# A change to a kernel

A Trainium2 kernel in raw Bass. Each change is traced through the code before it is run; then its result is given, and at the end why.

## The inputs

The reference program's inputs, by name, type and shape:

~~~text
L0_attn_x: float32 [16, 512, 128]
L0_attn_Wq: float32 [128, 128]
L0_attn_Wk: float32 [128, 128]
L0_attn_Wv: float32 [128, 128]
L0_attn_Wo: float32 [128, 128]
L0_attn_W_down_kv: float32 [128, 32]
L0_attn_W_up_k: float32 [32, 128]
L0_attn_W_up_v: float32 [32, 128]
L0_ffn_wq: float32 [128, 128]
L0_ffn_wk: float32 [128, 128]
L0_ffn_wv: float32 [128, 128]
L0_ffn_wo: float32 [128, 128]
L0_ffn_w_router: float32 [128, 8]
L0_ffn_wg: float32 [8, 128, 384]
L0_ffn_wu: float32 [8, 128, 384]
L0_ffn_wd: float32 [8, 384, 128]
L0_ffn_g1: float32 [128]
L0_ffn_g2: float32 [128]
~~~

## The kernel

This version passes the check below. Parts that the changes do not touch are left out, as marked.

~~~python
from contextlib import ExitStack
import numpy as np
import concourse.bass as bass
from concourse import mybir
F32 = mybir.dt.float32
BF16 = mybir.dt.bfloat16
ALU = mybir.AluOpType
ACT = mybir.ActivationFunctionType
AX = mybir.AxisListType
P = 128
BATCH, SEQ, D = 16, 512, 128
HEADS, HD = 16, 8
QT = SEQ // P
LATENT = 32
EXPERTS, HIDDEN = 8, 384
# ... lines 16 to 19 left out
DECAYED, CAUSAL = 1, 2
NB = 2 * BATCH
# ... lines 22 to 44 stand in the diff
        return 16 * MAX_LOADS[DECAYED] * (s + 1)
    n = GROUPS * BATCH
    return 16 * (MAX_LOADS[DECAYED] * n + MAX_LOADS[CAUSAL] * (s - n + 1))
def prep_chain(p, kind):
    return 2 * p if kind == DECAYED else 2 * BATCH + 6 * (p - BATCH)
def wait(eng, sem, value):
    if isinstance(value, int) and value <= 0:
        return
    eng.wait_ge(sem, value)
def wait_apart(eng, passed, sem, value):
    wait(eng, sem, value)
    if not isinstance(value, int):
        eng.sem_inc(passed, 1)
# ... lines 58 to 82 left out
def attention_program(nc, t):
    ctx = ExitStack()
    with ctx:
        def sb(name, shape, dt=F32):
            return ctx.enter_context(nc.sbuf_tensor(name, shape, dt))
        def pb(name, shape, dt=F32):
# ... lines 89 to 96 stand in the diff
        decay = sb("decay", [P, 2 * SEQ - P])
# ... lines 98 to 102 left out
        ones3 = sb("ones3", [3, SEQ], BF16)
        zeros3 = sb("zeros3", [3, SEQ], BF16)
# ... lines 105 to 127 left out
        max_t = sb("max_t", [3 * HEADS_PER_GROUP, SEQ], BF16)
        inverse = sb("inverse", [P, UNITS])
        g1 = sb("g1", [P, 1])
        wq = {DECAYED: sb("wq_a", [P, D]), CAUSAL: sb("wq_f", [P, D])}
        wk = {DECAYED: sb("wk_a", [P, D]), CAUSAL: sb("wk_f", [P, D])}
        wv = {DECAYED: sb("wv_a", [P, D]), CAUSAL: sb("wv_f", [P, D])}
# ... lines 134 to 139 stand in the diff
        bank = pb("bank", [P, SEQ])
        bank_bf = bank[:, :].bitcast(BF16)
        sp_passed, dve_passed, pool_passed = sem("sp_passed"), sem("dve_passed"), sem("pool_passed")
# ... lines 143 to 148 left out
        ones_loaded = sem("ones_loaded")
# ... lines 150 to 164 left out
        rest_ready = sem("rest_ready")
# ... lines 166 to 172 stand in the diff
        maxt_made, maxt_taken = sem("maxt_made"), sem("maxt_taken")
        max_rows_loaded = sem("max_rows_loaded")
        b_scored, b_exped, b_masked = sem("b_scored"), sem("b_exped"), sem("b_masked")
        pv_done, pv_taken = sem("pv_done"), sem("pv_taken")
# ... lines 177 to 199 left out
        def _(sp):
            for dst, src in ((wk_in, t["Wk"]), (wv_in, t["Wv"]), (up_k, t["Up_k"]), (up_v, t["Up_v"]),
                             (down, t["Down"])):
                sp.dma_start(dst, src).then_inc(wkv_loaded, 16)
            for dst, src in CONSTS:
# ... lines 205 to 215 stand in the diff
                wait_apart(sp, sp_passed, maxt_taken, s + 1)
# ... lines 217 to 244 stand in the diff
                    wait_apart(sp, sp_passed, xn_ready, p)
                    wait_apart(sp, sp_passed, y_ready, b - 1)
                    if kn == CAUSAL:
                        wait_apart(sp, sp_passed, y_stored, 16 * (p - BATCH + 1))
                    src = t["x"][p] if kn == DECAYED else t["x1"][p - BATCH]
                    sp.dma_start(x_in[:, :, :], src.rearrange("(t p) d -> p t d", p=P)).then_inc(x_loaded, 16)
                if kn == CAUSAL and ka == DECAYED:
                    wait_apart(sp, sp_passed, k_taken, BATCH)
                    sp.dma_start(grow[:, :], t["cosines"]).then_inc(rope_loaded, 16)
# ... lines 254 to 265 stand in the diff
                    wait_apart(sp, sp_passed, y_ready, q)
                    if kp == CAUSAL:
                        wait_apart(sp, sp_passed, ln_stored, 16 * (q - BATCH + 1))
                    src = t["x"][q] if kp == DECAYED else t["ln_x1"][q - BATCH]
                    sp.dma_start(residual[:, :, :], src.rearrange("(t p) d -> p t d", p=P))\
# ... lines 271 to 283 stand in the diff
                    sp.dma_start(dst.rearrange("(t p) d -> p t d", p=P), y[:, :, :]).then_inc(y_stored, 16)
            run_stream(sp, body)
            wait_apart(sp, sp_passed, y_stored, 16 * NB)
            wait_apart(sp, sp_passed, ln_stored, 16 * BATCH)
        @block.tensor
        def _(pe):
# ... lines 290 to 296 left out
            pe.wait_ge(fold_taken, 3)
# ... lines 298 to 313 stand in the diff
                h, n = HEADS_PER_GROUP * g + j, 64 * b + UNITS * g + u
# ... lines 315 to 331 stand in the diff
                if m == 0:
                    pe.wait_ge(b_masked, 64 * b + UNITS * g + HEADS_PER_GROUP * (kt + 1))
                if kt == 0 and m == 0:
                    wait(pe, pv_taken, GROUPS * b + g)
                    pe.wait_ge(v_taken, b + 1)
                cut = P * (kt + 1)
                up = (P * kt, SEQ, cut if kind == DECAYED else 0)
                pieces = [up, (0, cut, 0)] if kind == DECAYED else [up]
                if m == len(pieces):
# ... lines 341 to 347 stand in the diff
                        probs[:, slot, at:at + end - first],
                        start=(kt == 0 and m == 0), stop=(kt == QT - 1 and m == len(pieces) - 1))
                if m == len(pieces) - 1:
                    last.then_inc(pv_done, 1)
            def body(b, par, ka, kp, kn):
                p, q = b + 1, b - 1
                free = [(ot_taken, 4 * b - 3) if kp else (v_taken, b + 1) if ka else (fold_taken, 4)]
                def take_bank(taken, value):
                    wait(pe, *free[0])
                    free[0] = (taken, value)
                for g in range(GROUPS):
# ... lines 359 to 365 stand in the diff
                            for qt in range(QT):
                                last = nc.tensor.transpose(
# ... lines 368 to 374 stand in the diff
                            for qt in range(QT):
# ... lines 376 to 382 stand in the diff
                            else:
                                pe.wait_ge(xr_ready, p - BATCH + 1)
                            src = xn if kn == DECAYED else xr
# ... lines 386 to 422 stand in the diff
                                last = nc.tensor.matmul(bank[:, P * qt:P * (qt + 1)], o_t[:, P * qt:P * (qt + 1)],
                                                        wo[kp][:, :], start=True, stop=True)
                            last.then_inc(y_made, 1)
                        if ka:
# ... lines 427 to 436 stand in the diff
            for n, (dst, src) in enumerate(((wkv_t, bank[:, 0:P]), (down_t, bank[0:LATENT, 0:P]),
                                            (wk[DECAYED][:, :], bank[:, 0:P]), (wv[DECAYED][:, :], bank[:, 0:P]))):
                act.wait_ge(fold_made, n + 1)
                nc.scalar.activation(dst, src, ACT.Copy).then_inc(fold_taken, 1)
            def body(b, par, ka, kp, kn):
                p, q = b + 1, b - 1
                for g in range(GROUPS):
# ... lines 444 to 450 stand in the diff
                              .then_inc(y_taken, 1)
                        if now:
                            nb, ng, _, kind = now
                            kt = u // HEADS_PER_GROUP
# ... lines 455 to 469 stand in the diff
                            if not (isinstance(mb, int) and s == 0):
                                kb = DECAYED if isinstance(mb, int) and s <= GROUPS * BATCH else kind
# ... lines 472 to 478 stand in the diff
                            if kn == DECAYED:
# ... lines 480 to 483 left out
                        if kn:
                            for i, (sg, su) in enumerate(SPLIT_AT[kn]):
                                n = tensors_before(p, kn) + i
                                if (g, u) == (sg, su):
                                    act.wait_ge(scaled_ready, n + 1)
                                    wait(act, parts_stored, 48 * tensors_before(p, kn))
                                    nc.scalar.activation(parts[:, i, 0, :], scaled[:, i, :], ACT.Copy)\
                                      .then_inc(part0_ready, 1)
                                if (g, u) == (sg, su + 2):
# ... lines 493 to 506 stand in the diff
            run_stream(act, body)
        @block.vector
        def _(dve):
            def link(n, ins):
# ... lines 511 to 517 stand in the diff
            link(4, nc.vector.tensor_copy(ident_bf[:, :], ident[:, :]))
            nc.vector.tensor_scalar(wq[DECAYED][:, :], wq[DECAYED][:, :],
                                    float(1.0 / (np.sqrt(np.float32(D)) + 1e-8)), None, ALU.mult)
            link(5, nc.vector.tensor_scalar(wq[CAUSAL][:, :], wq[CAUSAL][:, :], HD ** -0.5, None, ALU.mult))
            half = HD // 2
# ... lines 523 to 528 left out
            link(7, nc.vector.memset(values[0][:, :, :, :], 1.0))
            link(8, nc.vector.memset(values[1][:, :, :, :], 1.0))
            def body(b, par, ka, kp, kn):
                p, q = b + 1, b - 1
# ... lines 533 to 543 stand in the diff
                            nc.vector.tensor_tensor(scaled[:, 3, :], bank[:, :], grow[:, :], ALU.mult)\
# ... lines 545 to 551 stand in the diff
                            nc.vector.tensor_tensor(y[:, :, :].rearrange("p t d -> p (t d)"), bank[:, :],
                                                    residual[:, :, :].rearrange("p t d -> p (t d)"), ALU.add)\
                              .then_inc(y_taken, 1)
                        if ka:
                            j, qt = divmod(u, QT)
# ... lines 557 to 559 left out
                            wait_apart(dve, dve_passed, a_scored, 64 * b + UNITS * g + u + 1)
                            if ka == DECAYED:
                                table, op, keys = decay[:, SEQ - P - P * qt:2 * SEQ - P - P * qt], ALU.mult, SEQ
                            else:
                                keys = P * (qt + 1)
                                table, op = causal[:, SEQ - keys:SEQ], ALU.add
                            nc.vector.tensor_tensor_reduce(
                                out=junk[:, u % 2, 0:keys], in0=score_a[u % 2][:, 0:keys], in1=table, scale=1.0, scalar=NEG,
                                op0=op, op1=ALU.max, accum_out=maxima[:, g, qt, j:j + 1]).then_inc(a_maxed, 1)
                        if (g, u) == (0, 2) and kn:
# ... lines 570 to 574 left out
                            wait_apart(dve, dve_passed, chain_done, prep_chain(p, kn))
# ... lines 576 to 582 stand in the diff
                                wait(dve, ln_stored, 16 * (p - BATCH))
                                wait(dve, xr_ready, p - BATCH)
                            for i in range(QT):
# ... lines 586 to 592 stand in the diff
                            inv = inverse[:, :].rearrange("p (t j) -> p t j", t=QT)
                            nc.vector.reciprocal(inv, view[:, :, :, HD]).then_inc(inverse_ready, 1)
                            dve.wait_ge(inverse_ready, s + 1)
                            if before[1] == 0:
                                wait(dve, oo_made, before[0])
                            h = HEADS_PER_GROUP * before[1]
# ... lines 599 to 605 stand in the diff
                                nc.vector.tensor_tensor(scaled[:, 0, :], bank[:, :], grow[:, :], ALU.mult)\
# ... lines 607 to 611 left out
                            else:
                                if ka == DECAYED:
# ... lines 614 to 624 stand in the diff
                        if kn:
                            for i, (sg, su) in enumerate(SPLIT_AT[kn]):
                                if (g, u) == (sg, su + 1):
# ... lines 628 to 634 stand in the diff
                            last.then_inc(y_bn_done, 1)
                            wait_apart(dve, dve_passed, y_bn_done, q + 1)
# ... lines 637 to 643 stand in the diff
                                                               y_rstd[:, i:i + 1], ALU.subtract, ALU.mult)
                            last.then_inc(y_normed, 1)
                        if (g, u) == (3, 6) and kp == CAUSAL:
# ... lines 647 to 649 left out
        @block.gpsimd
# ... lines 651 to 664 stand in the diff
                                            pattern=[[-1, P]], channel_multiplier=1)
# ... lines 666 to 671 left out
            def split_maxima(grp):
# ... lines 673 to 675 left out
                part = [max_parts[:, :, i, :] for i in range(3)]
                wait_apart(pool, pool_passed, a_maxed, 64 * b + UNITS * (g + 1))
# ... lines 678 to 680 left out
                nc.gpsimd.tensor_copy(part[0], rest).then_inc(max_chain, 1)
                wait_apart(pool, pool_passed, max_chain, 5 * s + 2)
                nc.gpsimd.tensor_tensor(rest2, rest, part[0], ALU.subtract).then_inc(max_chain, 1)
                wait_apart(pool, pool_passed, max_chain, 5 * s + 3)
                nc.gpsimd.tensor_copy(part[1], rest2).then_inc(max_chain, 1)
                wait_apart(pool, pool_passed, max_chain, 5 * s + 4)
                nc.gpsimd.tensor_tensor(part[2], rest2, part[1], ALU.subtract).then_inc(max_chain, 1)
            def body(b, par, ka, kp, kn):
                p, q = b + 1, b - 1
                for g in range(GROUPS):
                    now = finishing(b, g, par, ka, kp)
                    maxed = scored(b, g, par, ka, kp)
                    if maxed:
                        split_maxima(maxed)
                    for u in range(UNITS):
                        if now:
                            mask(now, u)
                        if (g, u) == (0, 2) and kn:
# ... lines 699 to 706 left out
                            if kn == CAUSAL:
# ... lines 708 to 716 left out
# ... lines 717 to 734 stand in the diff
                        if kn:
                            for i, (sg, su) in enumerate(SPLIT_AT[kn]):
                                if (g, u) == (sg, su + 3):
# ... lines 738 to 751 stand in the diff
                              .then_inc(y_ready, 1)
            run_stream(pool, body)
def experts_program(nc, t):
    ctx = ExitStack()
    with ctx:
        def sb(name, shape, dt=F32):
            return ctx.enter_context(nc.sbuf_tensor(name, shape, dt))
        def pb(name, shape, dt=F32):
            return ctx.enter_context(nc.psum_tensor(name, shape, dt))
        def sem(name):
            return ctx.enter_context(nc.semaphore(name))
# ... lines 763 to 799 left out
        sp_passed, dve_passed, pool_passed = sem("sp_passed"), sem("dve_passed"), sem("pool_passed")
# ... lines 801 to 833 left out
        def _(sp):
# ... lines 835 to 843 left out
            def body(n, par, more):
                real = not (isinstance(n, int) and n < 0)
                if real:
                    wait_apart(sp, sp_passed, out_ready, n - 1)
                    wait_apart(sp, sp_passed, x1_loaded, 16 * n)
                    sp.dma_start(x1[par][:, :, :], rows(t["x1"], n)).then_inc(x1_loaded, 16)
                if more and real:
                    wait_apart(sp, sp_passed, down_taken, EXPERTS * n)
                    wait_apart(sp, sp_passed, h_loaded, 16 * (n + 1))
                    sp.dma_start(h_in[1 - par][:, :, :], rows(t["h"], n + 1)).then_inc(h_loaded, 16)
                if real:
                    wait_apart(sp, sp_passed, out_ready, n + 1)
                    sp.dma_start(rows(t["out"], n), acc[par][:, :, :]).then_inc(out_stored, 16)
            run_groups(sp, body)
            wait_apart(sp, sp_passed, out_stored, 16 * BATCH)
# ... lines 859 to 928 left out
        def _(dve):
            dve.wait_ge(weights_loaded, 16 * NW)
            def body(n, par, more):
                real = not (isinstance(n, int) and n < 0)
                def add_up(x):
                    m = EXPERTS * n + x
                    dve.wait_ge(down_made, m + 1)
                    if x == 0:
                        dve.wait_ge(route_b, ROUTE * (n + 1))
                        wait(dve, out_stored, 16 * (n - 1))
# ... lines 939 to 945 left out
                for x in range(EXPERTS):
# ... lines 947 to 963 left out
                    if x == 6 and more:
                        k = ROUTE * (n + 1)
                        dve.wait_ge(e_ready, n + 2)
                        wide = [P, QT, EXPERTS, EXPERTS]
# ... lines 968 to 993 left out
                    for c in range(HC):
# ... lines 995 to 997 left out
                        if c == 0:
                            wait(dve, down_made, EXPERTS * n + x - 1)
# ... lines 1000 to 1020 left out
        def _(pool):
            nc.gpsimd.memset(half[:, :], -0.5).then_inc(half_ready, 1)
            wait_apart(pool, pool_passed, half_ready, 1)
            def body(n, par, more):
# ... lines 1025 to 1040 left out
                if real:
# ... lines 1042 to 1047 left out
                    nc.gpsimd.tensor_tensor(acc[par][:, :, :], acc[par][:, :, :], x1[par][:, :, :], ALU.add)\
# ... lines 1049 to 1055 stand in the diff
    experts_program(nc, t)
# ... lines 1057 to 1092 left out
~~~

## The check

Each version is built for the chip and then run in the instruction-level simulator with its race detector on. The run must end, and the outputs must be finite and agree with the reference within bounds. A version can fail by a data race, a semaphore race, a deadlock, NaN or inf, wrong values, a read of memory that it has not written, or a refusal by the build. The simulator fills memory that was never written with NaN and refuses most reads of bytes that still belong to an earlier tile. The race detector takes semaphore waits and drains, with what follows from them, as order. Queue order serves between TensorE's matmuls and transposes, except in the row-tile case below; on another engine it does not order a compute instruction's write after an earlier compute instruction's read, whatever the distance. It also counts as data races, when nothing orders them, two engines on one PSUM bank and 32-partition quadrant, reads included; two matmuls from different row tiles of one tiling mode into one bank and quadrant; and two Pool instructions in which different Q7 cores both read or both write the same 16 partitions, the cores being counted from each operand's start partition. A wait on an engine's compute instruction covers its earlier compute instructions. Most reads of SBUF or PSUM bytes last written under another tensor's name are refused, padding included.

## Change 1, to the kernel above

~~~diff
--- before.py
+++ after.py
@@ -22,23 +22,20 @@
 HEADS_PER_GROUP = 4
 GROUPS = HEADS // HEADS_PER_GROUP
 UNITS = HEADS_PER_GROUP * QT
-PROBS = 8
-Q_RUNS = [(0, 3), (0, 2), (0, 1)]
-K_RUNS = [(0, 1), (0, 1), (0, 1), (1, 1), (1, 1), (2, 1)]
-TERM_ROWS = 6 * HD
+TERMS = 6
+Q_RUNS = [(0, 3, 0), (3, 5, 0), (5, 6, 0)]
+K_RUNS = [(0, 3, 0), (3, 5, 1), (5, 6, 2)]
+TERM_ROWS = TERMS * HD
 MAX_ROW = TERM_ROWS
 Q_UP, K_DOWN, Q_DOWN, K_UP = range(4)
 STACKS = {DECAYED: [Q_UP, Q_DOWN, K_DOWN, K_UP], CAUSAL: [Q_UP, K_DOWN]}
-SPLIT_AT = {DECAYED: [(1, 2), (1, 5), (1, 8), (1, 11)], CAUSAL: [(1, 3), (2, 0)]}
-LOADS = {DECAYED: 2 * (len(Q_RUNS) + len(K_RUNS)) + 1, CAUSAL: len(Q_RUNS) + len(K_RUNS) + 1}
+SPLIT_AT = {DECAYED: [(1, 2), (1, 5), (1, 8), (1, 11)], CAUSAL: [(1, 5), (2, 2)]}
+NEAR_LOADS = 3
+FAR_LOADS = 2
 MAX_LOADS = {DECAYED: 6, CAUSAL: 3}
 PREP_CHAIN = {DECAYED: 2, CAUSAL: 6}
 def tensors_before(p, kind):
     return 4 * p if kind == DECAYED else 4 * BATCH + 2 * (p - BATCH)
-def stack_loads(p, kind):
-    if kind == DECAYED:
-        return 16 * LOADS[DECAYED] * (p + 1)
-    return 16 * (LOADS[DECAYED] * BATCH + LOADS[CAUSAL] * (p - BATCH + 1))
 def max_loads(b, g, kind):
     s = GROUPS * b + g
     if kind == DECAYED:
@@ -89,8 +86,9 @@
             return ctx.enter_context(nc.psum_tensor(name, shape, dt))
         def sem(name):
             return ctx.enter_context(nc.semaphore(name))
-        stack = [sb(f"stack{i}", [P, 4, HEADS, SEQ], BF16) for i in range(2)]
-        probs = sb("probs", [P, PROBS, SEQ + P])
+        near = [sb(f"near{i}", [P, 2, HEADS, SEQ], BF16) for i in range(2)]
+        far = sb("far", [P, 2, HEADS, SEQ], BF16)
+        probs = sb("probs", [P, UNITS, SEQ + P])
         scaled = sb("scaled", [P, 4, SEQ])
         parts = sb("parts", [P, 4, 3, SEQ], BF16)
         values = [sb(f"values{i}", [P, QT, HEADS, HD + 1]) for i in range(2)]
@@ -134,6 +132,8 @@
         wo = {DECAYED: sb("wo_a", [P, D]), CAUSAL: sb("wo_f", [P, D])}
         wq_rot = sb("wq_rot", [P, HEADS, HD])
         wk_rot = sb("wk_rot", [P, HEADS, HD])
+        def stacked(par, k):
+            return near[par][:, k, :, :] if k < 2 else far[:, k - 2, :, :]
         score_a = [pb(f"score_a{i}", [P, SEQ]) for i in range(2)]
         score_b = [pb(f"score_b{i}", [P, 2 * SEQ]) for i in range(2)]
         heads_sum = pb("heads_sum", [P, SEQ])
@@ -166,7 +166,7 @@
         part1_ready = sem("part1_ready")
         part2_ready = sem("part2_ready")
         parts_stored = sem("parts_stored")
-        stacks_loaded = sem("stacks_loaded")
+        near_loaded, far_loaded = sem("near_loaded"), sem("far_loaded")
         ln_stored = sem("ln_stored")
         a_scored, a_maxed = sem("a_scored"), sem("a_maxed")
         max_chain = sem("max_chain")
@@ -205,11 +205,10 @@
                 sp.dma_start(dst[:, :], src).then_inc(consts_loaded, 16)
             wait_apart(sp, sp_passed, pool_setup, 2)
             wait_apart(sp, sp_passed, dve_setup, 2)
-            for i in range(2):
-                for k in (K_DOWN, K_UP):
-                    sp.dma_start(stack[i][MAX_ROW:MAX_ROW + 3, k, :, :],
-                                 ones3[:, :].unsqueeze(1).to_broadcast([3, HEADS, SEQ])).then_inc(ones_loaded, 16)
-            wait_apart(sp, sp_passed, ones_loaded, 64)
+            for keys in (stacked(0, K_DOWN), stacked(1, K_DOWN), stacked(0, K_UP)):
+                sp.dma_start(keys[MAX_ROW:MAX_ROW + 3, :, :],
+                             ones3[:, :].unsqueeze(1).to_broadcast([3, HEADS, SEQ])).then_inc(ones_loaded, 16)
+            wait_apart(sp, sp_passed, ones_loaded, 48)
             def load_max_rows(grp):
                 b, g, par, kind = grp
                 s = GROUPS * b + g
@@ -217,28 +216,33 @@
                 h = HEADS_PER_GROUP * g
                 for q in (Q_UP, Q_DOWN)[:1 if kind == CAUSAL else 2]:
                     for i in range(3):
-                        sp.dma_start(stack[par][MAX_ROW + i:MAX_ROW + i + 1, q, h:h + HEADS_PER_GROUP, :],
+                        sp.dma_start(stacked(par, q)[MAX_ROW + i:MAX_ROW + i + 1, h:h + HEADS_PER_GROUP, :],
                                      max_t[HEADS_PER_GROUP * i:HEADS_PER_GROUP * (i + 1), :])\
                           .then_inc(max_rows_loaded, 16)
-            def store_parts(p, kind, i):
-                n = tensors_before(p, kind) + i
-                wait_apart(sp, sp_passed, part2_ready, n + 1)
-                if kind == CAUSAL or not (isinstance(p, int) and p == 0):
-                    wait_apart(sp, sp_passed, stacks_loaded, stack_loads(p - 1, DECAYED if (isinstance(p, int) and p <= BATCH) else kind))
+            def store_parts(p, kind, par, i):
+                wait_apart(sp, sp_passed, part2_ready, tensors_before(p, kind) + i + 1)
                 k = STACKS[kind][i]
-                for j in range(3):
-                    sp.dma_start(t["scratch"][k, :, j, :, :], parts[:, i, j, :]).then_inc(parts_stored, 16)
-            def load_stacks(p, kind, par):
+                dst = t["scratch"][par, k].rearrange("h d n s -> (h d) n s")
+                for first, end, part in Q_RUNS if k in (Q_UP, Q_DOWN) else K_RUNS:
+                    n = end - first
+                    src = parts[:, i, 0:n, :] if k in (Q_UP, Q_DOWN) else \
+                        parts[:, i, part:part + 1, :].to_broadcast([P, n, SEQ])
+                    sp.dma_start(dst[:, first:end, :], src).then_inc(parts_stored, 16)
+            def load_stack(par, k, h0, h1, signal):
+                src = t["scratch"][par, k, h0:h1].rearrange("h d n s -> (d n) h s")
+                sp.dma_start(stacked(par, k)[0:TERM_ROWS, h0:h1, :], src).then_inc(signal, 16)
+            def load_near(p, kind, par):
                 wait_apart(sp, sp_passed, parts_stored, 48 * (tensors_before(p, kind) + len(STACKS[kind])))
                 wait_apart(sp, sp_passed, b_scored, 64 * (p - 1))
-                for k in STACKS[kind]:
-                    row = 0
-                    for first, n in (Q_RUNS if k in (Q_UP, Q_DOWN) else K_RUNS):
-                        src = t["scratch"][k, :, first:first + n, :, :].rearrange("h t d n -> (t d) h n")
-                        sp.dma_start(stack[par][row:row + HD * n, k, :, :], src).then_inc(stacks_loaded, 16)
-                        row += HD * n
-                sp.dma_start(stack[par][MAX_ROW:MAX_ROW + 3, Q_UP, :, :],
-                             zeros3[:, :].unsqueeze(1).to_broadcast([3, HEADS, SEQ])).then_inc(stacks_loaded, 16)
+                load_stack(par, Q_UP, 0, HEADS, near_loaded)
+                load_stack(par, K_DOWN, 0, HEADS, near_loaded)
+                sp.dma_start(stacked(par, Q_UP)[MAX_ROW:MAX_ROW + 3, :, :],
+                             zeros3[:, :].unsqueeze(1).to_broadcast([3, HEADS, SEQ])).then_inc(near_loaded, 16)
+            def load_far(b, g, par):
+                wait_apart(sp, sp_passed, b_scored, 64 * (b - 1) + UNITS * (g + 1))
+                h = HEADS_PER_GROUP * g
+                load_stack(par, Q_DOWN, h, h + HEADS_PER_GROUP, far_loaded)
+                load_stack(par, K_UP, h, h + HEADS_PER_GROUP, far_loaded)
             def body(b, par, ka, kp, kn):
                 p, q = b + 1, b - 1
                 if kn:
@@ -254,12 +258,16 @@
                     sp.dma_start(shrink[:, :], t["sines"]).then_inc(rope_loaded, 16)
                 if kp:
                     load_max_rows(scored(b, 0, par, ka, kp))
+                if ka == DECAYED:
+                    load_far(b, 1, par)
                 if kn == CAUSAL:
                     wait_apart(sp, sp_passed, xn_ready, p + 1)
                     sp.dma_start(t["ln_x1"][p - BATCH].rearrange("(t p) d -> p t d", p=P), xn[:, :, :])\
                       .then_inc(ln_stored, 16)
                 if ka:
                     load_max_rows(scored(b, 1, par, ka, kp))
+                if ka == DECAYED:
+                    load_far(b, 2, par)
                 if kp:
                     if kn:
                         wait_apart(sp, sp_passed, xn_ready, p + 1)
@@ -271,13 +279,17 @@
                       .then_inc(residual_loaded, 16)
                 if kn:
                     for i in range(len(STACKS[kn])):
-                        store_parts(p, kn, i)
+                        store_parts(p, kn, 1 - par, i)
                 if ka:
                     load_max_rows(scored(b, 2, par, ka, kp))
+                if ka == DECAYED:
+                    load_far(b, 3, par)
                 if kn:
-                    load_stacks(p, kn, 1 - par)
+                    load_near(p, kn, 1 - par)
                 if ka:
                     load_max_rows(scored(b, 3, par, ka, kp))
+                if kn == DECAYED:
+                    load_far(p, 0, 1 - par)
                 if kp:
                     wait_apart(sp, sp_passed, y_ready, q + 1)
                     dst = t["x1"][q] if kp == DECAYED else t["h"][q - BATCH]
@@ -298,16 +310,16 @@
             nc.tensor.matmul(bank[:, 0:P], down_t, up_v, start=True, stop=True).then_inc(fold_made, 1)
             pe.wait_ge(fold_taken, 4)
             pe.wait_ge(dve_setup, 8)
-            pe.wait_ge(ones_loaded, 64)
+            pe.wait_ge(ones_loaded, 48)
             def score_for_max(b, par, kind, g, u):
                 j, qt = divmod(u, QT)
                 h, n = HEADS_PER_GROUP * g + j, 64 * b + UNITS * g + u
                 wait(pe, a_maxed, n - 1)
                 if g == 0 and u == 0:
-                    pe.wait_ge(stacks_loaded, stack_loads(b, kind))
+                    pe.wait_ge(near_loaded, 16 * NEAR_LOADS * (b + 1))
                 keys = SEQ if kind == DECAYED else P * (qt + 1)
-                nc.tensor.matmul(score_a[u % 2][:, 0:keys], stack[par][:, Q_UP, h, P * qt:P * (qt + 1)],
-                                 stack[par][:, K_DOWN, h, 0:keys], start=True, stop=True).then_inc(a_scored, 1)
+                nc.tensor.matmul(score_a[u % 2][:, 0:keys], stacked(par, Q_UP)[:, h, P * qt:P * (qt + 1)],
+                                 stacked(par, K_DOWN)[:, h, 0:keys], start=True, stop=True).then_inc(a_scored, 1)
             def score_minus_max(grp, u):
                 b, g, par, kind = grp
                 kt, j = divmod(u, HEADS_PER_GROUP)
@@ -315,17 +327,19 @@
                 wait(pe, b_exped, n - 1)
                 if u == 0:
                     pe.wait_ge(max_rows_loaded, max_loads(b, g, kind))
+                    if kind == DECAYED:
+                        pe.wait_ge(far_loaded, 16 * FAR_LOADS * (GROUPS * b + g + 1))
                 ps, cut = score_b[u % 2], P * (kt + 1)
                 keys = slice(P * kt, cut)
                 if kind == DECAYED:
-                    nc.tensor.matmul(ps[:, SEQ - cut:SEQ], stack[par][:, K_DOWN, h, keys],
-                                     stack[par][:, Q_UP, h, 0:cut], start=True, stop=True)
-                    nc.tensor.matmul(ps[:, SEQ:2 * SEQ - P * kt], stack[par][:, K_UP, h, keys],
-                                     stack[par][:, Q_DOWN, h, P * kt:SEQ], start=True, stop=True)\
+                    nc.tensor.matmul(ps[:, SEQ - cut:SEQ], stacked(par, K_DOWN)[:, h, keys],
+                                     stacked(par, Q_UP)[:, h, 0:cut], start=True, stop=True)
+                    nc.tensor.matmul(ps[:, SEQ:2 * SEQ - P * kt], stacked(par, K_UP)[:, h, keys],
+                                     stacked(par, Q_DOWN)[:, h, P * kt:SEQ], start=True, stop=True)\
                       .then_inc(b_scored, 1)
                 else:
-                    nc.tensor.matmul(ps[:, SEQ:2 * SEQ - P * kt], stack[par][:, K_DOWN, h, keys],
-                                     stack[par][:, Q_UP, h, P * kt:SEQ], start=True, stop=True)\
+                    nc.tensor.matmul(ps[:, SEQ:2 * SEQ - P * kt], stacked(par, K_DOWN)[:, h, keys],
+                                     stacked(par, Q_UP)[:, h, P * kt:SEQ], start=True, stop=True)\
                       .then_inc(b_scored, 1)
             def sum_values(grp, kt, m):
                 b, g, par, kind = grp
@@ -341,7 +355,7 @@
                     return
                 first, end, at = pieces[m]
                 for j in range(HEADS_PER_GROUP):
-                    slot = (HEADS_PER_GROUP * kt + j) % PROBS
+                    slot = HEADS_PER_GROUP * kt + j
                     last = nc.tensor.matmul(
                         heads_sum[32 * j:32 * j + HD + 1, first:end],
                         values[par][:, kt, HEADS_PER_GROUP * g + j, :],
@@ -359,7 +373,7 @@
                     now, before = finishing(b, g, par, ka, kp), flushed(b, g, par, ka, kp)
                     maxed = scored(b, g, par, ka, kp)
                     for u in range(UNITS):
-                        if u == 3 and maxed:
+                        if u == 4 and maxed:
                             s = GROUPS * maxed[0] + maxed[1]
                             take_bank(maxt_taken, s + 1)
                             pe.wait_ge(max_chain, 5 * (s + 1))
@@ -368,7 +382,7 @@
                                     bank_bf[0:3 * HEADS_PER_GROUP, P * qt:P * (qt + 1)],
                                     max_parts[:, qt, :, :].rearrange("p a j -> p (a j)"), ident_bf[:, :])
                             last.then_inc(maxt_made, 1)
-                        if u == 7 and before:
+                        if u == 9 and before:
                             s = GROUPS * before[0] + before[1]
                             take_bank(ot_taken, s + 1)
                             pe.wait_ge(pv_taken, s + 1)
@@ -376,7 +390,7 @@
                                 last = nc.tensor.transpose(bank[:, P * qt:P * (qt + 1)],
                                                            heads_t[:, P * qt:P * (qt + 1)], ident[:, :])
                             last.then_inc(ot_made, 1)
-                        if (g, u) == (0, 9) and kn:
+                        if (g, u) == (0, 12) and kn:
                             take_bank(xt_taken, p + 1)
                             if kn == DECAYED:
                                 pe.wait_ge(xn_ready, p + 1)
@@ -386,37 +400,37 @@
                             for qt in range(QT):
                                 last = nc.tensor.transpose(bank[:, P * qt:P * (qt + 1)], src[:, qt, :], ident[:, :])
                             last.then_inc(xt_made, 1)
-                        if (g, u) == (0, 12) and kn:
+                        if (g, u) == (0, 15) and kn:
                             take_bank(q_taken, p + 1)
                             pe.wait_ge(xt_taken, p + 1)
                             nc.tensor.matmul(bank[:, :], wq[kn][:, :], x_t[:, :], start=True, stop=True)\
                               .then_inc(q_made, 1)
-                        if (g, u) == (0, 15) and kn == CAUSAL:
+                        if (g, u) == (1, 1) and kn == CAUSAL:
                             take_bank(qrot_taken, p - BATCH + 1)
                             nc.tensor.matmul(bank[:, :], wq_rot[:, :, :].rearrange("p h d -> p (h d)"), x_t[:, :],
                                              start=True, stop=True).then_inc(qrot_made, 1)
-                        if (g, u) == ((0, 15) if kn == DECAYED else (1, 9)) and kn:
+                        if (g, u) == ((1, 1) if kn == DECAYED else (1, 12)) and kn:
                             take_bank(k_taken, p + 1)
                             nc.tensor.matmul(bank[:, :], wk[kn][:, :], x_t[:, :], start=True, stop=True)\
                               .then_inc(k_made, 1)
-                        if (g, u) == (1, 12) and kn == CAUSAL:
+                        if (g, u) == (1, 15) and kn == CAUSAL:
                             take_bank(krot_taken, p - BATCH + 1)
                             nc.tensor.matmul(bank[:, :], wk_rot[:, :, :].rearrange("p h d -> p (h d)"), x_t[:, :],
                                              start=True, stop=True).then_inc(krot_made, 1)
-                        if (g, u) == (2, 9) and kn:
+                        if (g, u) == (2, 12) and kn:
                             take_bank(v_taken, p + 1)
                             for kt in range(QT):
                                 last = nc.tensor.matmul(bank[:, P * kt:P * (kt + 1)], x_t[:, P * kt:P * (kt + 1)],
                                                         wv[kn][:, :], start=True, stop=True)
                             last.then_inc(v_made, 1)
-                        if (g, u) == (2, 12) and kp:
+                        if (g, u) == (2, 15) and kp:
                             take_bank(oo_taken, q + 1)
                             pe.wait_ge(ot_taken, GROUPS * b)
                             for qt in range(QT):
                                 last = nc.tensor.transpose(bank[:, P * qt:P * (qt + 1)],
                                                            o[:, qt, :, :].rearrange("p h d -> p (h d)"), ident[:, :])
                             last.then_inc(oo_made, 1)
-                        if (g, u) == (2, 15) and kp:
+                        if (g, u) == (3, 1) and kp:
                             take_bank(y_taken, q + 1)
                             pe.wait_ge(oo_taken, q + 1)
                             for qt in range(QT):
@@ -427,10 +441,11 @@
                             score_for_max(b, par, ka, g, u)
                         if now:
                             score_minus_max(now, u)
-                        if u in (1, 3) and before:
-                            sum_values(before, QT - 1, (u - 1) // 2)
-                        if u >= 5 and u % 2 and now:
-                            sum_values(now, (u - 5) // 4, (u - 5) // 2 % 2)
+                        if u in (1, 3, 5) and before:
+                            n = (u + UNITS - 7) // 2
+                            sum_values(before, n // 2, n % 2)
+                        if u >= 7 and u % 2 and now:
+                            sum_values(now, (u - 7) // 4, (u - 7) // 2 % 2)
             run_stream(pe, body)
         @block.scalar
         def _(act):
@@ -444,7 +459,7 @@
                     now, before = finishing(b, g, par, ka, kp), flushed(b, g, par, ka, kp)
                     maxed = scored(b, g, par, ka, kp)
                     for u in range(UNITS):
-                        if (g, u) == (3, 0) and kp == DECAYED:
+                        if (g, u) == (3, 3) and kp == DECAYED:
                             act.wait_ge(y_made, q + 1)
                             wait(act, y_stored, 16 * q)
                             nc.scalar.activation(y[:, :, :].rearrange("p t d -> p (t d)"), bank[:, :], ACT.Copy)\
@@ -455,15 +470,15 @@
                             wide = SEQ + P if kind == DECAYED else SEQ - P * kt
                             first = SEQ - P * (kt + 1) if kind == DECAYED else SEQ
                             act.wait_ge(b_scored, 64 * nb + UNITS * ng + u + 1)
-                            wait(act, pv_done, 16 * nb + 4 * ng + kt - 1)
-                            nc.scalar.activation(probs[:, u % PROBS, 0:wide], score_b[u % 2][:, first:first + wide],
+                            wait(act, pv_done, 16 * nb + 4 * ng + kt - 3)
+                            nc.scalar.activation(probs[:, u, 0:wide], score_b[u % 2][:, first:first + wide],
                                                  ACT.Exp).then_inc(b_exped, 1)
-                        if u == 4 and before:
+                        if u == 6 and before:
                             s = GROUPS * before[0] + before[1]
                             act.wait_ge(pv_done, QT * (s + 1))
                             wait(act, ot_made, s)
                             nc.scalar.activation(heads_t[:, :], heads_sum[:, :], ACT.Copy).then_inc(pv_taken, 1)
-                        if u == 4 and maxed:
+                        if u == 5 and maxed:
                             mb, mg, _, kind = maxed
                             s = GROUPS * mb + mg
                             act.wait_ge(maxt_made, s + 1)
@@ -472,7 +487,7 @@
                                 act.wait_ge(max_rows_loaded, max_loads(mb, mg - 1, kb))
                             nc.scalar.activation(max_t[:, :], bank_bf[0:3 * HEADS_PER_GROUP, 0:SEQ], ACT.Copy)\
                               .then_inc(maxt_taken, 1)
-                        if (g, u) == (0, 10) and kn:
+                        if (g, u) == (0, 13) and kn:
                             act.wait_ge(xt_made, p + 1)
                             wait(act, v_made, p)
                             wait(act, y_made, b - 1)
@@ -493,14 +508,14 @@
                                     act.wait_ge(rest_ready, n + 1)
                                     nc.scalar.activation(parts[:, i, 1, :], scaled[:, i, :], ACT.Copy)\
                                       .then_inc(part1_ready, 1)
-                        if (g, u) == (2, 10) and kn:
+                        if (g, u) == (2, 13) and kn:
                             act.wait_ge(v_made, p + 1)
                             wait(act, pv_done, 16 * b)
                             act.wait_ge(dve_setup, 8)
                             nc.scalar.activation(values[1 - par][:, :, :, 0:HD],
                                                  bank[:, :].rearrange("p (t h d) -> p t h d", t=QT, h=HEADS),
                                                  ACT.Copy).then_inc(v_taken, 1)
-                        if (g, u) == (2, 13) and kp:
+                        if (g, u) == (3, 0) and kp:
                             act.wait_ge(oo_made, q + 1)
                             act.wait_ge(v_made, min(p + 1, NB) if isinstance(p, int) else p + 1)
                             nc.scalar.activation(o_t[:, :], bank[:, :], ACT.Copy).then_inc(oo_taken, 1)
@@ -511,7 +526,8 @@
                 ins.then_inc(dve_setup, 1)
                 dve.wait_ge(dve_setup, n)
             link(1, nc.vector.memset(ones3[:, :], 1.0))
-            link(2, nc.vector.memset(stack[0][:, :, :, :].rearrange("p a h n -> p (a h n)").bitcast(F32), 0.0))
+            nc.vector.memset(near[0][:, :, :, :].rearrange("p a h n -> p (a h n)").bitcast(F32), 0.0)
+            link(2, nc.vector.memset(far[:, :, 0:HEADS // 2, :].rearrange("p a h n -> p a (h n)").bitcast(F32), 0.0))
             dve.wait_ge(wkv_loaded, 16 * 5)
             link(3, nc.vector.tensor_tensor(wkv, wk_in, wv_in, ALU.add))
             dve.wait_ge(consts_loaded, 16 * len(CONSTS))
@@ -533,11 +549,11 @@
                 for g in range(GROUPS):
                     before = flushed(b, g, par, ka, kp)
                     for u in range(UNITS):
-                        if (g, u) == (1, 0) and kn == CAUSAL:
+                        if (g, u) == (1, 3) and kn == CAUSAL:
                             dve.wait_ge(qrot_made, p - BATCH + 1)
                             nc.vector.tensor_tensor(scaled[:, 2, :], bank[:, :], shrink[:, :], ALU.mult)\
                               .then_inc(qrot_taken, 1)
-                        if (g, u) == (1, 0) and kn == DECAYED:
+                        if (g, u) == (1, 3) and kn == DECAYED:
                             dve.wait_ge(k_made, p + 1)
                             nc.vector.tensor_tensor(scaled[:, 2, :], bank[:, :], shrink[:, :], ALU.mult)\
                               .then_inc(scaled_ready, 1)
@@ -545,7 +561,7 @@
                               .then_inc(scaled_ready, 1)
                             dve.wait_ge(scaled_ready, 4 * (p + 1))
                             dve.sem_inc(k_taken, 1)
-                        if (g, u) == (3, 0) and kp == CAUSAL:
+                        if (g, u) == (3, 3) and kp == CAUSAL:
                             dve.wait_ge(y_made, q + 1)
                             dve.wait_ge(y_stored, 16 * q)
                             dve.wait_ge(residual_loaded, 16 * (q + 1))
@@ -576,7 +592,7 @@
                             for i in range(QT):
                                 last = nc.vector.bn_aggr(moments[:, i, :], bn[:, i, :])
                             last.then_inc(moments_ready, 1)
-                        if (g, u) == (0, 5) and kn:
+                        if (g, u) == (0, 7) and kn:
                             wait_apart(dve, dve_passed, chain_done, prep_chain(p, kn) + 2)
                             wait(dve, xt_made, p)
                             if kn == CAUSAL:
@@ -586,7 +602,7 @@
                                 last = nc.vector.tensor_scalar(xn[:, i, :], x_in[:, i, :], moments[:, i, 0:1],
                                                                rstd[:, i:i + 1], ALU.subtract, ALU.mult)
                             last.then_inc(xn_ready, 1)
-                        if u == 8 and before:
+                        if u == 10 and before:
                             s = GROUPS * before[0] + before[1]
                             dve.wait_ge(ot_made, s + 1)
                             view = bank[:, :].rearrange("p (t j e) -> p t j e", t=QT, j=HEADS_PER_GROUP)
@@ -599,7 +615,7 @@
                             nc.vector.tensor_tensor(o[:, :, h:h + HEADS_PER_GROUP, :], view[:, :, :, 0:HD],
                                                     inv.unsqueeze(3).to_broadcast([P, QT, HEADS_PER_GROUP, HD]),
                                                     ALU.mult).then_inc(ot_taken, 1)
-                        if (g, u) == (0, 13) and kn:
+                        if (g, u) == (1, 0) and kn:
                             dve.wait_ge(q_made, p + 1)
                             wait(dve, part2_ready, tensors_before(p, kn))
                             if kn == DECAYED:
@@ -614,11 +630,11 @@
                                     dve.wait_ge(rope_loaded, 32)
                                 nc.vector.tensor_tensor(scaled[:, 0, :], bank[:, :], grow[:, :], ALU.mult)\
                                   .then_inc(q_taken, 1)
-                        if (g, u) == (1, 10) and kn == CAUSAL:
+                        if (g, u) == (1, 13) and kn == CAUSAL:
                             dve.wait_ge(k_made, p + 1)
                             nc.vector.tensor_tensor(scaled[:, 1, :], bank[:, :], grow[:, :], ALU.mult)\
                               .then_inc(k_taken, 1)
-                        if (g, u) == (1, 13) and kn == CAUSAL:
+                        if (g, u) == (2, 0) and kn == CAUSAL:
                             dve.wait_ge(krot_made, p - BATCH + 1)
                             nc.vector.tensor_tensor(scaled[:, 3, :], bank[:, :], shrink[:, :], ALU.mult)\
                               .then_inc(krot_taken, 1)
@@ -628,7 +644,7 @@
                                     dve.wait_ge(part0_ready, tensors_before(p, kn) + i + 1)
                                     nc.vector.tensor_tensor(scaled[:, i, :], scaled[:, i, :], parts[:, i, 0, :],
                                                             ALU.subtract).then_inc(rest_ready, 1)
-                        if (g, u) == (3, 2) and kp == DECAYED:
+                        if (g, u) == (3, 4) and kp == DECAYED:
                             dve.wait_ge(y_taken, q + 1)
                             for i in range(QT):
                                 last = nc.vector.bn_stats(y_bn[:, i, :], y[:, i, :])
@@ -637,7 +653,7 @@
                             for i in range(QT):
                                 last = nc.vector.bn_aggr(y_moments[:, i, :], y_bn[:, i, :])
                             last.then_inc(y_moments_ready, 1)
-                        if (g, u) == (3, 6) and kp == DECAYED:
+                        if (g, u) == (3, 8) and kp == DECAYED:
                             dve.wait_ge(y_chain, 2 * (q + 1))
                             for i in range(QT):
                                 last = nc.vector.tensor_scalar(y[:, i, :], y[:, i, :], y_moments[:, i, 0:1],
@@ -651,14 +667,15 @@
         def _(pool):
             nc.gpsimd.memset(zeros3[:, :], 0.0)
             nc.gpsimd.memset(minus_half[:, :], -0.5).then_inc(pool_setup, 1)
-            nc.gpsimd.memset(stack[1][:, :, :, :].rearrange("p a h n -> p (a h n)").bitcast(F32), 0.0)\
+            nc.gpsimd.memset(near[1][:, :, :, :].rearrange("p a h n -> p (a h n)").bitcast(F32), 0.0)
+            nc.gpsimd.memset(far[:, :, HEADS // 2:HEADS, :].rearrange("p a h n -> p a (h n)").bitcast(F32), 0.0)\
               .then_inc(pool_setup, 1)
             wait_apart(pool, pool_passed, pool_setup, 2)
             def mask(grp, u):
                 b, g, _, kind = grp
                 kt, j = divmod(u, HEADS_PER_GROUP)
                 wait_apart(pool, pool_passed, b_exped, 64 * b + UNITS * g + u + 1)
-                tile = probs[:, u % PROBS, :]
+                tile = probs[:, u, :]
                 if kind == DECAYED:
                     low, high = tile[:, P * kt:P * (kt + 1)], tile[:, P * (kt + 1):P * (kt + 2)]
                     nc.gpsimd.affine_select(out=low, in_=low, compare_op=ALU.is_ge, fill=0.0, base=0,
@@ -717,18 +734,18 @@
                                 wait_apart(pool, pool_passed, chain_done, c + 5)
                                 nc.gpsimd.tensor_tensor(rms[:, :], small[:, 3, :], minus_half[:, :], ALU.pow)\
                                   .then_inc(chain_done, 1)
-                        if (g, u) == (0, 6) and kn == CAUSAL:
+                        if (g, u) == (0, 7) and kn == CAUSAL:
                             wait_apart(pool, pool_passed, chain_done, prep_chain(p, kn) + 6)
                             wait_apart(pool, pool_passed, xn_ready, p + 1)
                             wait_apart(pool, pool_passed, xt_made, p)
                             nc.gpsimd.tensor_tensor(xr[:, :, :], xn[:, :, :],
                                                     rms[:, :].unsqueeze(2).to_broadcast([P, QT, D]), ALU.mult)\
                               .then_inc(xr_ready, 1)
-                        if (g, u) == (1, 1) and kn == CAUSAL:
+                        if (g, u) == (1, 3) and kn == CAUSAL:
                             wait_apart(pool, pool_passed, qrot_taken, p - BATCH + 1)
                             nc.gpsimd.tensor_tensor(scaled[:, 0, :], scaled[:, 0, :], scaled[:, 2, :], ALU.add)\
                               .then_inc(scaled_ready, 1)
-                        if (g, u) == (1, 14) and kn == CAUSAL:
+                        if (g, u) == (2, 1) and kn == CAUSAL:
                             wait_apart(pool, pool_passed, krot_taken, p - BATCH + 1)
                             nc.gpsimd.tensor_tensor(scaled[:, 1, :], scaled[:, 1, :], scaled[:, 3, :], ALU.add)\
                               .then_inc(scaled_ready, 1)
@@ -738,14 +755,14 @@
                                     wait_apart(pool, pool_passed, part1_ready, tensors_before(p, kn) + i + 1)
                                     nc.gpsimd.tensor_tensor(parts[:, i, 2, :], scaled[:, i, :], parts[:, i, 1, :],
                                                             ALU.subtract).then_inc(part2_ready, 1)
-                        if (g, u) == (3, 2) and kp == DECAYED:
+                        if (g, u) == (3, 4) and kp == DECAYED:
                             wait_apart(pool, pool_passed, y_moments_ready, q + 1)
                             nc.gpsimd.tensor_scalar(y_small[:, :], y_moments[:, :, 1], LN_EPS, None, ALU.add)\
                               .then_inc(y_chain, 1)
                             wait_apart(pool, pool_passed, y_chain, 2 * q + 1)
                             nc.gpsimd.tensor_tensor(y_rstd[:, :], y_small[:, :], minus_half[:, :], ALU.pow)\
                               .then_inc(y_chain, 1)
-                        if (g, u) == (3, 6) and kp == DECAYED:
+                        if (g, u) == (3, 8) and kp == DECAYED:
                             wait_apart(pool, pool_passed, y_normed, q + 1)
                             wait_apart(pool, pool_passed, residual_loaded, 16 * (q + 1))
                             nc.gpsimd.tensor_tensor(y[:, :, :], y[:, :, :], residual[:, :, :], ALU.add)\
@@ -1049,7 +1066,7 @@
                       .then_inc(out_ready, 1)
             run_groups(pool, body)
 def sandwich_kernel(nc, t):
-    t["scratch"] = nc.dram_tensor("split_parts", (4, HEADS, 3, HD, SEQ), BF16, kind="Internal").ap()
+    t["scratch"] = nc.dram_tensor("split_terms", (2, 4, HEADS, HD, TERMS, SEQ), BF16, kind="Internal").ap()
     for name in ("x1", "ln_x1", "h"):
         t[name] = nc.dram_tensor(f"kept_{name}", (BATCH, SEQ, D), F32, kind="Internal").ap()
     attention_program(nc, t)
~~~

### Trace

1. Hunks in order.
 - Constants: `PROBS` goes. `TERMS = 6`, new run tuples, new `SPLIT_AT`, `NEAR_LOADS = 3`, `FAR_LOADS = 2`. `stack_loads` goes.
 - SBUF: `stack` becomes `near[2]` plus one shared `far`. `probs` has 16 slots. `stacked(par, k)` selects between them.
 - Semaphores: `stacks_loaded` becomes `near_loaded` and `far_loaded`. `ones_loaded` totals 48.
 - SP: rewritten store and load functions, with `load_far` spread through the body.
 - PE, ACT, DVE, Pool: moved `u` positions, `probs[:, u, ...]`, a `pv_done` offset of -3, and a new flush schedule.
 - Memsets split over `near` and `far`. DRAM scratch is (2, 4, 16, 8, 6, 512).

2. Space. The old stacks took 2 x 64 KiB. Now `near` takes 2 x 32 KiB and `far` 32 KiB. `probs` goes from 20 to 40 KiB. The net change is -12 KiB, so space is no concern.

3. Do the terms pair up? Q stores write parts 0,1,2 | 0,1 | 0. K stores write 0,0,0 | 1,1 | 2. The products are q0k0, q1k0, q2k0, q0k1, q1k1, q0k2. `"h d n s -> (d n) h s"` merges d (stride 6*512) with n (stride 512), giving 48 rows in the same order for Q and K. `MAX_ROW` = 48, and the SBUF side steps partitions only in dim 0. Each tensor makes three stores, so `48 * ...` still matches `parts_stored`.

4. First writes. DVE clears `near[0]` and heads 0-7 of `far`; Pool clears `near[1]` and heads 8-15. `link(2, ...)` and `pool_setup` 2 cover the earlier memset on each engine. SP waits on both before the ones rows, and PE waits `ones_loaded, 48`. Rows 51-127 are therefore zero, and none of the bytes is unwritten.

5. Scratch reuse: `store_parts` lost its wait on `stacks_loaded`. Batch p writes the parity that p-2 read. Can a far read of (p-2, 3) still be running? `part2_ready` comes from Pool in g = 1 at the earliest, after `mask(now, 0)`. That waits on `b_exped` for the group finishing there. The bodies of `finishing` and `scored` are left out. The counts (`ot_taken, GROUPS * b` at (2,15)) put the finishing group two behind, so it is (b-1, 3), which is p-2's last group. PE waited `far_loaded` before scoring it, provided that wait itself is sound. Near reads are covered by `near_loaded`.

6. `probs` with 16 slots. Slot u was last used by group s-1 at the same kt, whose sum makes `pv_done` 4(s-1)+kt+1 = 4s+kt-3, which is the value waited for. Sums: `now` at u = 7, 9, 11, 13, 15 gives (0,0), (0,1), (1,0), (1,1), (2,0). `before` at u = 1, 3, 5 gives n = 5, 6, 7, that is (2,1), (3,0), (3,1). All eight are present. ACT takes `heads_sum` at u = 6, before PE's next sum at 7.

7. Bank order. PE takes `bank` at 4, 9, 12, 15, (1,1), (1,4), ..., (2,12), (2,15), (3,1), (3,4). Takers sit at 5, 10, 13, (1,0), (1,3), (1,5), ..., (2,13), (3,0), (3,3). Each taker falls between its maker and the next maker. No cycle appears: for u = 4, ACT needs `maxt_made`, issued before PE's u = 4 score, and the previous group's `max_rows_loaded`.

8. `near_loaded`: can a later load's increments meet an earlier wait? `load_near(p)` waits `b_scored, 64 * (p - 1)` = 64b. PE reaches that count in body b, g = 1, after it passed `near_loaded, 48(b+1)` at (0,0). So the next increments follow the previous wait. That wait also covers the last reads of the overwritten `near`. This one is ordered.

9. `far` overwrites. `load_far(b, g)` waits `b_scored, 64(b-1)+16(g+1)`, so batch b-1 has finished that group's heads. Max rows for `Q_DOWN` follow `maxt_taken`, later still in PE order. Write-after-read holds.

10. `far_loaded`: the same question as step 8. First trips: the prologue runs `load_far(0, 0, ...)`, whose wait value is -64+16, so none is issued. Body 0 runs `load_far(0, 1, par)`, with value -64+32, again none. Then `load_far(0, 2, par)` has -16, none. The waits between are `xn_ready` with its x load, and `maxt_taken` for max rows. None is on `far_loaded`, and PE first waits on it when it finishes (0,0), in g = 2.

11. PE's first wait is `far_loaded, 16 * 2 * 1` = 32. By then SP may have issued six far DMAs, 96 increments in all: two for each of groups 0, 1 and 2. Some engines' increments for group 2's DMAs may arrive while group 1's are still landing on others; with group 0's, they can help fill the count of PE's next wait, that for (0,1). Does the single SP queue close this? The Trainium skill's DMA page states that completion is not FIFO per issuing engine. It also warns that in-flight DMAs sharing a semaphore can fill each other's count. So the queue alone does not.

12. Middle trip, b = 5. PE waits 32*21 = 672 for group (5,0). `load_far(5, 1)` waited only for `b_scored` 256+32 = 288, which proves that PE passed `far_loaded` for (4,1). That does not prove loads (4,2), (4,3), (5,0) complete. SP itself never waits on `far_loaded`. The race therefore recurs each batch. At b = 15, `load_far(15, 3)` may precede the wait for (15,1) likewise.

13. Could `max_rows_loaded` close it? That semaphore counts other DMAs, and its count does not show the far ones complete. The experts' SP code has `wait_apart(sp, sp_passed, x1_loaded, 16 * n)` before the next `x1_loaded` DMA; nothing of that kind stands before the far loads. The consequence of an early release is PE reading heads 4-7 of `far` during their write.

14. Weighing. Layout, space, slots and bank order hold on the printed lines. The fault is PE's `far_loaded` wait, which later group loads can meet from the first batch on. It shows as a semaphore race, with a data race on `far` as its consequence. The forecast is that the detector reports the wait met by different increments.

Verdict before the run: it fails with a semaphore race (chance of passing: 10 in 100).

### Result

The version failed with a semaphore race.

~~~text
SemaphoreRace: PE (I-995) waits for semaphore $136 far_loaded >= 64, which can be met by SP (I-100) (incremented it to 48), SP (I-101) (incremented it to 64) and also by SP (I-134) (incremented it to 112), SP (I-135) (incremented it to 128): on hardware the wait may pass after either.
~~~

## Trying a fix

Steps 10 to 12 of the trace found this. In the message, PE's `far_loaded` >= 64 is the wait for group (0,1), whose load ends at 48 and 64; 112 and 128 belong to `load_far(0, 3, par)`. Before each load SP must await the completion of all earlier far loads.

~~~diff
--- before.py
+++ after.py
@@ -241,4 +241,5 @@
             def load_far(b, g, par):
                 wait_apart(sp, sp_passed, b_scored, 64 * (b - 1) + UNITS * (g + 1))
+                wait_apart(sp, sp_passed, far_loaded, 16 * FAR_LOADS * (GROUPS * b + g))
                 h = HEADS_PER_GROUP * g
                 load_stack(par, Q_DOWN, h, h + HEADS_PER_GROUP, far_loaded)
~~~

Group n = 4b + g is now issued only after `far_loaded` >= 32n, so its increments follow every increment that an earlier PE wait counts. The totals stay as they are, and n = 0 issues no wait. SP waits only for DMAs it has already issued, so no cycle arises. `near_loaded` is already ordered through the projections or `b_scored`. What remains is a second fault hidden behind the first, likely only in lines left out. Chance of passing: 87 in 100.

The patched version passed the check.

The pass confirms that ordering each far pair after all earlier pairs removes the reported race; the patched version was not run on a chip. The patch cures the fault and gives up the overlap between far pairs of different groups. While SP waits, it also holds back the DMAs that stand behind the wait. "SP must await the completion of all earlier far loads" is too strong: separate semaphores for loads in flight would also serve. The remark on left-out lines in the forecast is a guess.

## Why change 1 failed

An increment that a wait does not count is safe when it is ordered after that wait or after the increments that the wait counted; those of `load_far(0, 3)` were ordered after neither. The Trainium skill's DMA page gives the reason: completion is not FIFO per issuing engine. Before the change, `store_parts` waited on `stacks_loaded` for the previous batch, so the next batch's loads followed. On a chip PE could multiply stale or partly landed `far` rows (not run).

The trace in hindsight. The forecast was right, by the real cause. Steps 10 to 12 decided it.

Step 8: "So the next increments follow the previous wait" rests on `b_scored` 64b. At b = 0 that value is 0, and `wait` issues nothing. The order there comes from `parts_stored` 384, whose chain runs through PE's `xt_made` and `q_made`, issued after its `near_loaded` wait. The conclusion stands.

Step 11 worked the wait for (0,1) with groups 1 and 2. The message names that wait with group 3's increments; PE had passed the wait for 32 without a report.

Step 12 says that `load_far(5, 1)` "waited only for `b_scored`" 288. That is false: SP first runs `load_max_rows(scored(b, 0, par, ka, kp))`, which waits for `maxt_taken`. By the group offsets inferred in step 5, that follows PE's `far_loaded` wait for (4,2), so only (4,3) and (5,0) are left with their waits not passed. The race in later batches stands.

Steps 5, 11 and 12 rest on the left-out `finishing`, and the correction of step 12 on the left-out `scored` too.

To carry over. When a change splits a load into several DMA groups that count on one semaphore, check that each later group's increments are ordered after every earlier wait on that semaphore, or after the increments which such a wait counts. A wait of the issuing engine for the earlier groups' full count is one way to get this order. Evaluate any other guarding wait at the first batch, where its value may be zero or below and no wait is issued.
